# A change to a kernel

A Trainium2 kernel in Tile. Each change is traced through the code before it is run; then its result is given, and at the end why.

## The reference

~~~python
import numpy as np
import jax
import jax.numpy as jnp
def _softmax(x, axis=-1):
    return jax.nn.softmax(x, axis=axis)
def _gelu(x):
    return jax.nn.gelu(x, approximate=True)
def _silu(x):
    return jax.nn.silu(x)
def _sigmoid(x):
    return jax.nn.sigmoid(x)
def _layernorm(x, axis=-1, eps=1e-05):
    m = jnp.mean(x, axis=axis, keepdims=True)
    v = jnp.var(x, axis=axis, keepdims=True)
    return (x - m) / jnp.sqrt(v + eps)
def _scatter_add(tgt, idx, src, axis=0):
    return tgt.at[idx].add(src)
def _segment_sum(src, seg, n):
    return jax.ops.segment_sum(src, seg, n)
kernel_name = 'mk_cond_resid_d1_seqx_r2_4806c4'
def setup_inputs(seed: int=0):
    np.random.seed(seed)
    _w = jnp.asarray
    def _rec_inputs():
        import jax
        import jax.numpy as jnp
        _rk = jax.random.key(seed)
        x = 0.000341 + 1 * jax.random.normal(jax.random.fold_in(_rk, 1), (4, 1024, 512), jnp.float32)
        _lenS = 1024 - jax.random.randint(jax.random.fold_in(_rk, 7), (4,), 0, max(1, 1024 // 4) + 1, jnp.int32)
        _lenS2 = 1024 - jax.random.randint(jax.random.fold_in(_rk, 8), (4,), 0, max(1, 1024 // 4) + 1, jnp.int32)
        cond_512 = -0.003599 + 1.01223 * jax.random.normal(jax.random.fold_in(_rk, 11), (4, 256), jnp.float32)
        return (x, cond_512)
    x, cond_512 = _rec_inputs()
    def _L0_cond_setup():
        import jax, jax.numpy as jnp
        import numpy as np
        B, L, D = (8, 1024, 512)
        key = jax.random.key(seed)
        k0, k1, k2, k3 = jax.random.split(key, 4)
        hidden0 = jax.random.normal(k0, (B, D // 2), dtype=jnp.float32)
        hidden1 = jax.random.normal(k1, (B, D // 2), dtype=jnp.float32)
        x = jax.random.normal(k2, (B, L, D), dtype=jnp.float32)
        W = jax.random.normal(k3, (3 * D, D), dtype=jnp.float32) * (1.0 / np.sqrt(3 * D))
        b = jnp.zeros((D,), dtype=jnp.float32)
        return {'hidden0': hidden0, 'hidden1': hidden1, 'x': x, 'W': W, 'b': b}
    _L0_cond_all = _L0_cond_setup()
    _L0_cond_in = {k: v for k, v in _L0_cond_all.items() if k in ('W', 'b')}
    del _L0_cond_all
    return {'x': x, 'cond_512': cond_512, 'L0_cond_W': _L0_cond_in['W'], 'L0_cond_b': _L0_cond_in['b']}
def reference(x, cond_512, L0_cond_W, L0_cond_b):
    import jax
    import jax.numpy as jnp
    def _L0_cond_ref(hidden0, hidden1, x, W, b):
        import jax, jax.numpy as jnp
        import numpy as np
        B, L, D = (8, 1024, 512)
        hidden = jnp.concatenate([hidden0, hidden1], axis=-1)
        x_mean = jnp.mean(x, axis=1, keepdims=True)
        ones_L = jnp.ones((1, L, 1), dtype=x.dtype)
        fused = jnp.concatenate([x, x_mean * ones_L, hidden[:, None, :] * ones_L], axis=-1)
        relation = jax.nn.relu(jnp.einsum('bld,do->blo', fused, W) + b)
        return relation
    x = x + _L0_cond_ref(cond_512, cond_512, x, L0_cond_W, L0_cond_b)
    return x
_drawn_inputs = setup_inputs
def setup_inputs(seed=0):
    import zlib
    import numpy as np
    out = dict(_drawn_inputs(seed))
    spreads = {'L0_cond_b': (0.0, 0.1)}
    factors = {}
    for name, (base, spread) in spreads.items():
        noise = np.random.default_rng([zlib.crc32(name.encode()), seed]).standard_normal(out[name].shape)
        drawn = base * np.exp(spread * noise) if base else spread * noise
        out[name] = jnp.asarray(drawn.astype(out[name].dtype))
    for name, factor in factors.items():
        out[name] = (out[name] * factor).astype(out[name].dtype)
    return out
~~~

## The kernel

This version passes the check below.

~~~python
from contextlib import ExitStack
import concourse.bass as bass
import concourse.tile as tile
from concourse import mybir
from concourse.masks import make_identity
from concourse._compat import with_exitstack
F32 = mybir.dt.float32
F32R = mybir.dt.float32r
BF16 = mybir.dt.bfloat16
AF = mybir.ActivationFunctionType
ALU = mybir.AluOpType
AX = mybir.AxisListType
PSUM = bass.MemoryType.PSUM
N_WARM = 11
@with_exitstack
def kernel_body(
    ctx: ExitStack,
    tc: tile.TileContext,
    x: bass.AP,
    cond: bass.AP,
    W: bass.AP,
    b: bass.AP,
    out: bass.AP,
):
    nc = tc.nc
    B, L, D = x.shape
    H = cond.shape[1]
    P = 128
    Q = 32
    NQ = P // Q
    J = D // P
    KH = H // P
    T = 512
    NB = T // Q
    GR = L // T
    NG = B * GR
    HT = T // 2
    HB = NB // 2
    NZ = 6
    LEAD = 11
    const = ctx.enter_context(tc.tile_pool(name="const", bufs=1))
    zpool = ctx.enter_context(tc.tile_pool(name="zpool", bufs=NZ))
    spool = ctx.enter_context(tc.tile_pool(name="spool", bufs=J + LEAD))
    small = ctx.enter_context(tc.tile_pool(name="small", bufs=2))
    rpool = ctx.enter_context(tc.tile_pool(name="rpool", bufs=4))
    opool = ctx.enter_context(tc.tile_pool(name="opool", bufs=2))
    ps_o = ctx.enter_context(tc.tile_pool(name="ps_o", bufs=6, space=PSUM))
    ps_x = ctx.enter_context(tc.tile_pool(name="ps_x", bufs=2, space=PSUM))
    ctx.enter_context(tc.manual_schedule())
    xv = x.rearrange("r (g n t) (i d) -> (r g) i t n d", t=Q, n=NB, i=NQ)
    ov = out.rearrange("r (g n t) (i d) -> (r g) i t n d", t=Q, n=NB, i=NQ)
    Wv = W.rearrange("(s i j a) o -> s i a j o", i=NQ, j=J, a=Q)
    def quarter(i):
        return slice(i * Q, (i + 1) * Q)
    ident = const.tile([P, P], F32, name="ident")
    make_identity(nc, ident)
    zs = {}
    def load_x(g, n0=0, n1=NB, engines=(nc.sync,) * 4):
        if g not in zs:
            zs[g] = zpool.tile([P, NB, P], F32, tag="z", name=f"z{g}")
        for i in range(NQ):
            engines[i].dma_start(out=zs[g][quarter(i), n0:n1], in_=xv[g, i, :, n0:n1])
    def load_w(w, s, j0=0, j1=J, engines=(nc.sync,) * 4):
        for i in range(NQ):
            engines[i].dma_start(out=w[quarter(i), j0:j1], in_=Wv[s, i, :, j0:j1])
    both = (nc.sync, nc.sync, nc.scalar, nc.scalar)
    w_x = const.tile([P, J, D], F32, name="w_x")
    w_mean = const.tile([P, J, D], F32, name="w_mean")
    load_x(0, 0, HB, both)
    load_w(w_x, 0, 0, J // 2, both)
    load_w(w_x, 0, J // 2, J)
    c_sb = const.tile([B, H], F32, name="c_sb")
    nc.gpsimd.dma_start(out=c_sb, in_=cond)
    bT = const.tile([P, J], F32, name="bT")
    for i in range(NQ):
        nc.gpsimd.dma_start(
            out=bT[quarter(i)], in_=b.rearrange("(i j a) -> i a j", i=NQ, j=J)[i]
        )
    load_x(0, HB, NB)
    load_x(1)
    load_w(w_mean, 1)
    w_cond = const.tile([P, 2, KH * D], F32, name="w_cond")
    nc.sync.dma_start(
        out=w_cond.rearrange("p s (h o) -> p s h o", h=KH),
        in_=W[2 * D : 3 * D].rearrange("(s h p) o -> p s h o", p=P, h=KH),
    )
    for g in range(2, NZ):
        load_x(g)
    warm = const.tile([P, T], BF16, name="warm")
    nc.vector.memset(warm, 0.0)
    ones = const.tile([P, 1], F32, name="ones")
    nc.vector.memset(ones, 1.0)
    table_warm = const.tile([P, 1], F32, name="table_warm")
    nc.scalar.activation(table_warm, ones, AF.Relu)
    pw = ps_x.tile([P, T], F32, tag="aux", name="pw")
    pt = pw[:, : KH * B].rearrange("p (h b) -> p h b", h=KH)
    cT = const.tile([P, KH, B], F32, name="cT")
    def warm_up(n):
        for _ in range(n):
            nc.tensor.matmul(
                pw[:, KH * B :], lhsT=warm[:, :P], rhs=warm[:, KH * B :], start=True, stop=True
            )
    warm_up(N_WARM - 4)
    for h in range(KH):
        nc.tensor.matmul(
            pt[:, h, :], lhsT=c_sb[:, h * P : (h + 1) * P], rhs=ident[:B, :B],
            start=True, stop=True,
        )
    warm_up(4)
    quarters = const.tile([P, NQ, Q], F32, name="quarters")
    w_hi = const.tile([P, J, D], F32R, name="w_hi")
    w_lo = const.tile([P, J, D], F32R, name="w_lo")
    def given(t):
        return t.rearrange("p (i c a) -> p c i a", i=NQ, c=J)
    def reordered(t):
        return t.rearrange("p (c i a) -> p c i a", c=J, i=NQ)
    def split_w_hi(eng, j):
        out_, in_ = reordered(w_hi[:, j, :]), given(w_x[:, j, :])
        if eng is nc.scalar:
            eng.activation(out_, in_, AF.Copy)
        else:
            eng.tensor_copy(out_, in_)
    def split_w_lo(eng, j):
        eng.tensor_tensor(
            reordered(w_lo[:, j, :]),
            given(w_x[:, j, :]),
            reordered(w_hi[:, j, :].bitcast(F32)),
            ALU.subtract,
        )
    xT, hi, lo, sums = {}, {}, {}, {}
    NS = GR + 1
    def prep_tiles(g):
        r, s = divmod(g, GR)
        if s == 0:
            sums[r] = small.tile([P, J, NS], F32, tag="sums", name=f"sums{r}")
            if r:
                nc.gpsimd.memset(sums[r], 0.0)
        hi[g], lo[g] = [], []
    def turn(g, j, t0=0, t1=T):
        if not t0:
            if g > 1:
                xT[g, j] = ps_x.tile([P, T], F32, tag="aux", name=f"xT{g}_{j}")
            elif not j:
                first = opool.tile([P, J, T], F32, tag="o", name=f"xT{g}")
                for k in range(J):
                    xT[g, k] = first[:, k, :]
            hi[g].append(spool.tile([P, T], F32R, tag="hi", name=f"hi{g}_{j}"))
            lo[g].append(spool.tile([P, T], F32R, tag="lo", name=f"lo{g}_{j}"))
        nc.vector.transpose(
            xT[g, j][:, t0:t1].rearrange("p (n t) -> p n t", t=Q),
            zs[g][:, t0 // Q : t1 // Q, j * Q : (j + 1) * Q],
        )
    def split_hi(g, j, t0=0, t1=T):
        r, s = divmod(g, GR)
        if t0:
            s = NS - 1
        nc.scalar.activation(
            hi[g][j][:, t0:t1], xT[g, j][:, t0:t1], AF.Copy,
            accum_out=sums[r][:, j, s : s + 1],
        )
    def split_lo(g, j, t0=0, t1=T):
        nc.vector.tensor_tensor(
            lo[g][j][:, t0:t1], xT[g, j][:, t0:t1], hi[g][j][:, t0:t1].bitcast(F32),
            ALU.subtract,
        )
    wc = const.tile([P, KH * D], F32, name="wc")
    parts, totals = {}, {}
    def cond_weights(eng):
        eng.tensor_tensor(wc, w_cond[:, 0, :], w_cond[:, 1, :], ALU.add)
    def weigh_cond(r, eng):
        terms = small.tile([P, J + KH, D], F32, tag="terms", bufs=1, name=f"terms{r}")
        for k in range(KH):
            nc.scalar.activation(
                terms[:, J + k, :], wc[:, k * D : (k + 1) * D], AF.Copy,
                scale=cT[:, k, r : r + 1],
            )
        eng.tensor_tensor(terms[:, J, :], terms[:, J, :], terms[:, J + 1, :], ALU.add)
        parts[r] = terms
    def total(r):
        tot = small.tile([P, J], F32, tag="tot", name=f"tot{r}")
        nc.vector.tensor_reduce(tot, sums[r], AX.X, ALU.add)
        nc.vector.tensor_scalar(tot, tot, 1.0 / L, None, ALU.mult)
        totals[r] = tot
    def weigh_mean(r):
        for j in range(J):
            nc.scalar.activation(
                parts[r][:, j, :], w_mean[:, j, :], AF.Copy, scale=totals[r][:, j : j + 1]
            )
    def add_up(r, eng):
        t = parts[r]
        eng.tensor_tensor(t[:, 0:2, :], t[:, 0:2, :], t[:, 2:4, :], ALU.add)
        eng.tensor_tensor(t[:, 0, :], t[:, 0, :], t[:, 1, :], ALU.add)
        eng.tensor_tensor(t[:, 0, :], t[:, 0, :], t[:, J, :], ALU.add)
    def add_partitions(r):
        terms = parts[r]
        turned = terms[:, 1, :]
        nc.vector.transpose(turned, terms[:, 0, :])
        s = small.tile([P, D // Q], F32, tag="s", name=f"s{r}")
        nc.vector.tensor_reduce(s, turned.rearrange("p (k a) -> p k a", a=Q), AX.X, ALU.add)
        parts[r] = s
    biases = {}
    def bias_term(r):
        pb = ps_x.tile([P, NQ, J], F32, tag="aux", name=f"pb{r}")
        nc.tensor.matmul(
            pb.rearrange("p i c -> p (i c)"), lhsT=quarters.rearrange("p i a -> p (i a)"),
            rhs=parts.pop(r), start=True, stop=True,
        )
        t = small.tile([P, J], F32, tag="bias", name=f"bias{r}")
        for i in range(NQ):
            q = quarter(i)
            nc.vector.tensor_tensor(t[q], pb[q, i, :], bT[q], ALU.add)
        biases[r] = t
    def bank(g, c):
        return ps_o.tile([P, T], F32, tag="po", name=f"po{g}_{c}")
    def passes(g):
        return ((w_hi, hi[g]), (w_lo, hi[g]), (w_hi, lo[g]))
    def product(po, g, c, t0=0, t1=T):
        n = 0
        for w, v in passes(g):
            for j in range(J):
                nc.tensor.matmul(
                    po[:, t0:t1], lhsT=w[:, j, c * P : (c + 1) * P], rhs=v[j][:, t0:t1],
                    start=(n == 0), stop=(n == 3 * J - 1),
                )
                n += 1
    def product_in_order(pos, order, t0, t1):
        for n, (w, v, j) in enumerate(order):
            for c in range(J):
                nc.tensor.matmul(
                    pos[c][:, t0:t1], lhsT=w[:, j, c * P : (c + 1) * P], rhs=v[j][:, t0:t1],
                    start=(n == 0), stop=(n == len(order) - 1),
                )
    outs, ys = {}, {}
    def keep(g, c, po):
        y = rpool.tile([P, T], F32, tag="kept", name=f"kept{g}_{c}")
        nc.scalar.activation(y, po, AF.Copy)
        return y
    def relu(g, c, po, t0=0, t1=T):
        y = rpool.tile([P, T], F32, tag="y", name=f"y{g}_{c}_{t0}")
        nc.scalar.activation(
            y[:, t0:t1], po[:, t0:t1], AF.Relu, bias=biases[g // GR][:, c : c + 1]
        )
        ys[g, c, t0] = y
    def turn_back(g, c, t0=0, t1=T):
        if g not in outs:
            outs[g] = opool.tile([P, NB, P], F32, tag="o", name=f"o{g}")
        nc.vector.transpose(
            outs[g][:, t0 // Q : t1 // Q, c * Q : (c + 1) * Q],
            ys.pop((g, c, t0))[:, t0:t1].rearrange("p (n t) -> p n t", t=Q),
        )
    def add_x(eng, g, n0, n1, c=None):
        d = slice(0, P) if c is None else slice(c * Q, (c + 1) * Q)
        o = outs[g][:, n0:n1, d]
        eng.tensor_tensor(o, o, zs[g][:, n0:n1, d], ALU.add)
    def store(g, n0=0, n1=NB, engines=(nc.sync,) * 4):
        for i in range(NQ):
            engines[i].dma_start(out=ov[g, i, :, n0:n1], in_=outs[g][quarter(i), n0:n1])
    prep_tiles(0)
    prep_tiles(1)
    for j in range(J):
        turn(0, j, 0, HT)
        split_hi(0, j, 0, HT)
    split_w_hi(nc.vector, 0)
    split_w_hi(nc.scalar, 1)
    split_lo(0, 0, 0, HT)
    split_lo(0, 1, 0, HT)
    split_w_hi(nc.vector, 3)
    split_w_hi(nc.scalar, 2)
    split_lo(0, 2, 0, HT)
    split_lo(0, 3, 0, HT)
    for j in range(J):
        split_w_lo(nc.vector if j < J // 2 else nc.gpsimd, j)
    for j in range(J):
        turn(0, j, HT, T)
        split_hi(0, j, HT, T)
    for j in range(J):
        split_lo(0, j, HT, T)
    nc.vector.tensor_copy(cT, pt)
    pos = [bank(0, c) for c in range(J)]
    product_in_order(
        pos,
        [(w_hi, hi[0], 0), (w_hi, hi[0], 1), (w_hi, lo[0], 0), (w_hi, lo[0], 1)]
        + [(w_hi, hi[0], 3), (w_hi, hi[0], 2), (w_hi, lo[0], 3), (w_hi, lo[0], 2)]
        + [(w_lo, hi[0], j) for j in range(J)],
        0, HT,
    )
    for j in range(J):
        turn(1, j)
        split_hi(1, j)
    split_lo(1, 0)
    total(0)
    for j in range(1, J):
        split_lo(1, j)
    delta = small.tile([P, Q], F32, tag="delta", bufs=1, name="delta")
    nc.vector.tensor_reduce(
        delta, ident.rearrange("p (i a) -> p a i", i=NQ), AX.X, ALU.add
    )
    nc.vector.tensor_copy(quarters, delta.unsqueeze(1).to_broadcast([P, NQ, Q]))
    product_in_order(pos, [(w, v, j) for w, v in passes(0) for j in range(J)], HT, T)
    cond_weights(nc.vector)
    kept = [keep(0, c, pos[c]) for c in range(J)]
    weigh_cond(0, nc.vector)
    weigh_mean(0)
    add_up(0, nc.vector)
    add_partitions(0)
    waiting = [(0, c, kept[c]) for c in range(J)]
    in_sbuf = {(0, c) for c in range(J)}
    ready, turned = [], []
    todo = [(g, j) for g in range(2, NG) for j in range(J)]
    at = {}
    def split_turned(step):
        while turned:
            g, j = turned.pop(0)
            split_lo(g, j)
            if g % GR == GR - 1:
                r = g // GR
                if j == 0:
                    weigh_cond(r, nc.vector if r == 1 else nc.gpsimd)
                elif j == J - 1:
                    total(r)
                    at.setdefault(step + 1, []).append(lambda r=r: weigh_mean(r))
                    eng, n = (nc.vector, 0) if r == 1 else (nc.gpsimd, 3)
                    at.setdefault(step + 2, []).append(lambda r=r, eng=eng: add_up(r, eng))
                    at.setdefault(step + 2 + n, []).append(lambda r=r: add_partitions(r))
                    at.setdefault(step + 3 + n, []).append(lambda r=r: bias_term(r))
    def turn_back_ready():
        while ready:
            g, c = ready.pop(0)
            turn_back(g, c)
            if c == J - 1:
                add_x(nc.gpsimd, g, 0, HB)
                add_x(nc.gpsimd, g, HB, NB)
                store(g)
                if g + NZ < NG:
                    load_x(g + NZ)
    for g in range(1, NG - 1):
        for c in range(J):
            step = g * J + c
            po = bank(g, c)
            product(po, g, c)
            if step == 2 * J - 1:
                bias_term(0)
            for f in at.pop(step, []):
                f()
            fresh = []
            while waiting and waiting[0][0] // GR in biases and len(fresh) < 2:
                g1, c1, po1 = waiting.pop(0)
                relu(g1, c1, po1)
                fresh.append((g1, c1))
            new = 0
            while todo and new < 2 and todo[0][0] * J + todo[0][1] <= step + LEAD:
                g1, c1 = todo.pop(0)
                if c1 == 0:
                    prep_tiles(g1)
                turn(g1, c1)
                split_hi(g1, c1)
                split_turned(step)
                turned.append((g1, c1))
                new += 1
            if not new:
                split_turned(step)
            turn_back_ready()
            ready += fresh
            held = [n for n, (g1, c1, po1) in enumerate(waiting) if not (g1, c1) in in_sbuf]
            if len(held) > 4:
                g1, c1, po1 = waiting[held[0]]
                waiting[held[0]] = (g1, c1, keep(g1, c1, po1))
                in_sbuf.add((g1, c1))
            waiting.append((g, c, po))
    g = NG - 1
    for t0 in (0, HT):
        n0, n1 = t0 // Q, (t0 + HT) // Q
        for c in range(J):
            po = bank(g, c)
            product(po, g, c, t0, t0 + HT)
            turn_back_ready()
            for f in at.pop(g * J + c, []) if not t0 else []:
                f()
            while waiting:
                g1, c1, po1 = waiting.pop(0)
                relu(g1, c1, po1)
                ready.append((g1, c1))
            relu(g, c, po, t0, t0 + HT)
            turn_back(g, c, t0, t0 + HT)
            add_x(nc.vector if t0 and c == J - 1 else nc.gpsimd, g, n0, n1, c)
        store(g, n0, n1, (nc.sync, nc.sync, nc.sync, nc.gpsimd) if t0 else (nc.sync,) * 4)
_INS = ["x", "cond_512", "L0_cond_W", "L0_cond_b"]
_OUTS = [((4, 1024, 512), "float32")]
def kernel(**inputs):
    import numpy as _np
    import concourse.bacc as _bacc
    import concourse.tile as _tile
    from concourse import mybir as _mybir
    from concourse.bass_utils import run_bass_kernel_spmd as _run
    nc = _bacc.Bacc("TRN2", target_bir_lowering=False, num_devices=1)
    arrays, args = {}, []
    for name in _INS:
        a = _np.ascontiguousarray(inputs[name])
        arrays[f"in_{name}_dram"] = a
        args.append(nc.dram_tensor(f"in_{name}_dram", a.shape, _mybir.dt.from_np(a.dtype), kind="ExternalInput").ap())
    for i, (shape, dtype) in enumerate(_OUTS):
        dt = _mybir.dt.from_np(_np.dtype(dtype))
        args.append(nc.dram_tensor(f"out_{i}_dram", shape, dt, kind="ExternalOutput").ap())
    with _tile.TileContext(nc) as tc:
        kernel_body(tc, *args)
    r = _run(nc, [arrays], core_ids=[0])
    return r.results[0]["out_0_dram"]
~~~

## The check

Each version is built for the chip and then run in the instruction-level simulator with its race detector on. The run must end, and the outputs must be finite and agree with the reference within bounds. A version can fail by a data race, a semaphore race, a deadlock, NaN or inf, wrong values, a read of memory that it has not written, or a refusal by the build. The simulator fills memory that was never written with NaN and refuses most reads of bytes that still belong to an earlier tile. Tile gives a tile its slot at its first write; tiles of one tag take their slots in the order in which the code first writes them, while other ready work may be reordered; a deadlock over slots is found when the kernel is built.

## Change 1, to the kernel above

~~~diff
--- before.py
+++ after.py
@@ -167,14 +167,13 @@
     parts, totals = {}, {}
     def cond_weights(eng):
         eng.tensor_tensor(wc, w_cond[:, 0, :], w_cond[:, 1, :], ALU.add)
-    def weigh_cond(r, eng):
+    def weigh_cond(r):
         terms = small.tile([P, J + KH, D], F32, tag="terms", bufs=1, name=f"terms{r}")
         for k in range(KH):
             nc.scalar.activation(
                 terms[:, J + k, :], wc[:, k * D : (k + 1) * D], AF.Copy,
                 scale=cT[:, k, r : r + 1],
             )
-        eng.tensor_tensor(terms[:, J, :], terms[:, J, :], terms[:, J + 1, :], ALU.add)
         parts[r] = terms
     def total(r):
         tot = small.tile([P, J], F32, tag="tot", name=f"tot{r}")
@@ -190,7 +189,8 @@
         t = parts[r]
         eng.tensor_tensor(t[:, 0:2, :], t[:, 0:2, :], t[:, 2:4, :], ALU.add)
         eng.tensor_tensor(t[:, 0, :], t[:, 0, :], t[:, 1, :], ALU.add)
-        eng.tensor_tensor(t[:, 0, :], t[:, 0, :], t[:, J, :], ALU.add)
+        for k in range(KH):
+            eng.tensor_tensor(t[:, 0, :], t[:, 0, :], t[:, J + k, :], ALU.add)
     def add_partitions(r):
         terms = parts[r]
         turned = terms[:, 1, :]
@@ -297,32 +297,32 @@
     )
     nc.vector.tensor_copy(quarters, delta.unsqueeze(1).to_broadcast([P, NQ, Q]))
     product_in_order(pos, [(w, v, j) for w, v in passes(0) for j in range(J)], HT, T)
-    cond_weights(nc.vector)
     kept = [keep(0, c, pos[c]) for c in range(J)]
-    weigh_cond(0, nc.vector)
-    weigh_mean(0)
-    add_up(0, nc.vector)
-    add_partitions(0)
     waiting = [(0, c, kept[c]) for c in range(J)]
     in_sbuf = {(0, c) for c in range(J)}
     ready, turned = [], []
     todo = [(g, j) for g in range(2, NG) for j in range(J)]
-    at = {}
+    at = {
+        J: [lambda: cond_weights(nc.gpsimd)],
+        J + 1: [lambda: weigh_cond(0), lambda: weigh_mean(0)],
+        J + 2: [lambda: add_up(0, nc.vector), lambda: add_partitions(0)],
+        J + 3: [lambda: bias_term(0)],
+    }
     def split_turned(step):
         while turned:
             g, j = turned.pop(0)
             split_lo(g, j)
             if g % GR == GR - 1:
                 r = g // GR
-                if j == 0:
-                    weigh_cond(r, nc.vector if r == 1 else nc.gpsimd)
-                elif j == J - 1:
+                if j == J - 1:
                     total(r)
-                    at.setdefault(step + 1, []).append(lambda r=r: weigh_mean(r))
                     eng, n = (nc.vector, 0) if r == 1 else (nc.gpsimd, 3)
-                    at.setdefault(step + 2, []).append(lambda r=r, eng=eng: add_up(r, eng))
-                    at.setdefault(step + 2 + n, []).append(lambda r=r: add_partitions(r))
-                    at.setdefault(step + 3 + n, []).append(lambda r=r: bias_term(r))
+                    at.setdefault(step + 1, []).extend(
+                        [lambda: weigh_cond(r), lambda: weigh_mean(r)]
+                    )
+                    at.setdefault(step + 2, []).append(lambda: add_up(r, eng))
+                    at.setdefault(step + 2 + n, []).append(lambda: add_partitions(r))
+                    at.setdefault(step + 3 + n, []).append(lambda: bias_term(r))
     def turn_back_ready():
         while ready:
             g, c = ready.pop(0)
@@ -338,10 +338,6 @@
             step = g * J + c
             po = bank(g, c)
             product(po, g, c)
-            if step == 2 * J - 1:
-                bias_term(0)
-            for f in at.pop(step, []):
-                f()
             fresh = []
             while waiting and waiting[0][0] // GR in biases and len(fresh) < 2:
                 g1, c1, po1 = waiting.pop(0)
@@ -359,6 +355,10 @@
                 new += 1
             if not new:
                 split_turned(step)
+            if step in at:
+                split_turned(step)
+            for f in at.pop(step, []):
+                f()
             turn_back_ready()
             ready += fresh
             held = [n for n, (g1, c1, po1) in enumerate(waiting) if not (g1, c1) in in_sbuf]
~~~

### Trace

1. The diff, hunk by hunk.
 - `weigh_cond(r)` loses its engine argument and the sum of `terms[:, J]` and `terms[:, J+1]`; it touches tag `terms` (bufs=1).
 - `add_up` adds `t[:, J + k, :]` for k = 0, 1 into `t[:, 0, :]`.
 - The straight-line chain for r = 0 moves into `at`: keys 4, 5, 6, 7, with `cond_weights` on gpsimd.
 - `split_turned` drops the j == 0 branch. `weigh_cond(r)` is queued beside `weigh_mean(r)`, and the lambdas lose their default arguments.
 - The `at.pop(step)` loop and `bias_term(0)` leave the place right after `product`.
 - They now come after the turns, preceded by `if step in at: split_turned(step)`. This touches tag `aux` (2 banks), `biases`, and through `waiting` the tags `po` (6), `kept` (4) and `y` (4).

2. Arithmetic of the bias. Before, slice J received J + (J+1) and was then added to slice 0. Now slices 4 and 5 are added separately to slice 0. Both are written by `terms[:, J + k, :]` in `weigh_cond`, and slices 0..3 by `weigh_mean`. The same six terms are summed, in another order, all in SBUF float32. `wc` is written at step 4 on gpsimd from two SBUF slices and read on scalar at step 5; Tile tracks that cross-engine read. Nothing unwritten is read.

3. Do the lambdas bind late? `r` and `eng` are locals of one `split_turned` call, and each call has its own cells. They would be rebound only if the same call popped a second tile of an odd g with j == J - 1. `turned` never holds more than one tile between calls, because each turn calls `split_turned` before appending. So `r` and `eng` keep their values.

4. Schedule of turns (J = 4, LEAD = 11, NG = 8; the loop covers steps 4..27). Tile number n = 4g + j is admitted when n <= step + 11, at most two per step.
 - Steps 4..10: tiles 8,9 / 10,11 / 12,13 / 14,15 / 16,17 / 18,19 / 20,21.
 - From step 11, one per step: tile 22 at 11, 23 at 12, 24 at 13, up to 31 at 20.

5. When each r fires.
 - r = 1: tile 15 = (3,3) is turned at step 7. Key 7 is in `at`, so the new `split_turned` processes it at step 7, queueing keys 8, 8, 9, 9 and 10. `bias_term(1)` is at 10.
 - r = 2: tile 23 = (5,3) is turned at step 12. Key 12 is absent, so it is split at step 13, with n = 3: keys 14, 15, 18, 19.
 - r = 3: tile 31 = (7,3) is turned at step 20. Key 20 is absent. At step 21 `todo` is empty and `if not new` splits it: keys 22, 23, 26, 27.
 So `bias_term(3)` runs at step 27, inside the loop, and no key is left over.

6. `aux` banks. Does `pb` find a slot? At steps 7, 10, 19 and 27 the inserted `split_turned(step)` issues the last reads of the pending `xT` tiles before `bias_term` takes a bank. That line closes the question. `terms` has one buffer: `add_partitions(0)` is at 6, `weigh_cond(1)` at 8, and `add_partitions(1)` at 9 precedes `weigh_cond(2)` at 14, whose successor is at 22 after 18. No overlap.

7. `po` and `kept`. `biases[0]` now appears at the end of step 7, so relus start at step 8, two per step. Held banks after steps 4..8: 1, 2, 3, 4, 5. At step 9 the sixth bank is taken and `len(held)` = 5 > 4, so (1,0) is kept; `kept(0,0)` was read by its relu at step 8, which frees a `kept` slot. At step 10 live banks are 5 + 1 = 6. Later counts shrink: after step 16 only (4,0) waits. At steps 16..19 group 4 fills four banks, and `biases[2]` exists for step 20. Six banks are enough.

8. The tail. Group 5 drains: relus of (4,0),(4,1) at 20, (4,2),(4,3) at 21, (5,0),(5,1) at 22, (5,2) at 23, (5,3) at 24. Group 6 products are at steps 24..27. At step 27 the line `while waiting and waiting[0][0] // GR in biases` runs before `bias_term(3)`, because the pop now lies below it. 3 is not in `biases`, so no relu is issued. After step 27 `waiting` is (6,0),(6,1),(6,2),(6,3), and `ready` holds nothing of group 6. Formerly the pop came first, so step 27 issued relus for (6,0),(6,1) and only two tiles waited for the tail.

9. How many `y` tiles does the tail need at once? At g = 7, t0 = 0, c = 0: `turn_back_ready()` has nothing of group 6 to turn. Then `while waiting:` issues `relu(6,0)` to `relu(6,3)`: four tiles of tag `y`, all four slots of `rpool` (bufs=4). They go to `ready`, not yet turned back. Next, `relu(g, c, po, t0, t0 + HT)` writes a fifth `y` tile, `y7_0_0`. Its slot is the one of `y6_0_0`, freed by the read in `turn_back(6, 0)`. That call is issued only at c = 1, in the next `turn_back_ready()`.

10. Can reordering rescue it? Before c = 1 the code issues `turn_back(7, 0, 0, HT)` on vector, which reads `y7_0_0`. It is also the first to create `outs[7]`, tag `o`; `outs[6]` does not exist yet, since no tile of group 6 has been turned back. So o7's first write stands before o6's first write in the code, and tiles of one tag are first written in code order. The cycle is:
 - `relu(7,0)` needs the slot held by `y6_0_0`;
 - that slot needs `turn_back(6,0)`, the first write of o6;
 - o6's first write follows o7's, which is `turn_back(7,0)`;
 - `turn_back(7,0)` needs `relu(7,0)`.
 Hoisting other ready work does not break it. Under plain program order the vector queue shows the same cycle: the Trainium skill's PSUM page describes VectorE's queue as strict FIFO, so `turn_back(6,0)` cannot pass `turn_back(7,0)`. The other `y` slots do not help either, because (6,1) to (6,3) are turned back later still.

11. Check of the count against the passing code. There, step 28 turned back (6,0),(6,1) first, then wrote (6,2),(6,3) and (7,0): at most three `y` tiles pending. Four slots were enough, and o6 was created before o7. The move of the pop by half a step makes the difference. Inside the main loop, two fresh plus two not yet turned back is four, which still fits.

12. Weighing. The arithmetic, lambdas, `aux`, `terms`, `po` and `kept` hold. The fifth `y` tile in the tail forms a cycle on every schedule, independent of timing, and slot deadlocks are found while the kernel is built, before any value is computed. The forecast is a deadlock over tag `y` at `relu(7, 0, ...)`.

Verdict before the run: it deadlocks (chance of passing: 4 in 100).

### Result

The version deadlocked.

~~~text
DeadlockException: Deadlock detected!
Tile y7_0_0_1049 (needed by I-1050, InstActivation from kernel.py::240) is waiting for a slot of tag 'y' of pool 'rpool' (bufs=4); all of that tag's slots are held by y6_0_0_1041, y6_1_0_1043, y6_2_0_1045, y6_3_0_1047.
Tile po7_2_1154 (needed by I-1155, InstMatmult from kernel.py::221) is waiting for a slot of tag 'po' of pool 'ps_o' (bufs=6); all of that tag's slots are held by po7_0_1028, po7_0_1120, po7_1_1054, po7_1_1137, po7_2_1082, po7_3_1099.
If the tiles on a line above must be live at the same time, raise bufs= for their tag or give some of them another tag.
  line 404, in kernel: with _tile.TileContext(nc) as tc:
~~~

## Trying a fix

Steps 9 and 10 found this: `y7_0_0` waits in `rpool` (bufs=4) for slots held by `y6_0_0` to `y6_3_0`. The second line, `po7_2` against six group 7 banks in `ps_o`, follows. Each group 6 tile must be turned back before `relu(7, 0)`.

~~~diff
--- before.py
+++ after.py
@@ -381,4 +381,5 @@
                 relu(g1, c1, po1)
                 ready.append((g1, c1))
+                turn_back_ready()
             relu(g, c, po, t0, t0 + HT)
             turn_back(g, c, t0, t0 + HT)
~~~

Each `relu` of group 6 is now followed by its `turn_back`, so `y7_0_0` follows the release of `y6_0_0`, and o6 is first written before o7. The `o` slots come from o4 and o5, whose stores stand earlier. The tail holds four waiting `po` banks plus one, within six. `aux` and `terms` recount without overlap. The remaining risk is a race or value fault that the build failure hid, which looks small. Chance of passing: 93 in 100.

The patched version passed the check.

The run confirms that the patched version builds and agrees with the reference; it was not run on a chip. The patch cures the fault. The cause's "Each group 6 tile must be turned back" asks too much: turning back (6,0) alone would free one slot and create `o6` before `o7`. The other three now also precede `turn_back(7, 0, ...)` on vector. The tail's earlier `turn_back_ready()` now finds `ready` empty.

## Why change 1 failed

The rule is the stated one: a tile gets its slot at its first write, and tiles of one tag are first written in code order. A fifth `y` tile therefore needs one of the four earlier ones to be read first, by a call that can run before the fifth is written.

Before the change, the pop stood above the relu loop, so step 27 took two tiles of group 6 out of `waiting`. They were turned back at the start of the tail, which left room for three more and created `o6` first. That the `o` order closes the cycle follows from the code and the rule; the message names no tile of tag `o`.

On a chip. The build stops while the instructions are being ordered, so no program exists and nothing reaches a chip.

On a chip. The build stops while the instructions are being ordered, so no program exists and nothing reaches a chip.

The trace in hindsight. Step 9 decided it, with the fifth `y` tile. Step 8 supplied the count by noticing that the relu loop now precedes `bias_term(3)`, and step 10 the reason why reordering cannot help. Two details of the trace are false, and neither changes its forecast. Step 3 says that the locals would be rebound only by a tile with j == J - 1, but `r = g // GR` runs for every tile of an odd g; its conclusion holds because one call never pops two tiles. Step 6 counts step 27 among those where the inserted `split_turned(step)` issues last reads, but tile 31 was split at step 21 and nothing is pending at 27. The failing version never reached values; the patched version leaves the lines that steps 2 to 7 discuss unchanged, and it passed.

To carry over. When a deferred bias moves below the loop that consumes it, recount how many pending tiles reach the tail. Compare the tail's writes of a tag before the first read that frees a slot with `bufs`, and see which tile of the output tag is first written first.
